# A change to a kernel

A Trainium2 kernel in raw Bass. Each change is traced through the code before it is run; then its result is given, and at the end why.

## The inputs

From the reference program:

~~~python
kernel_name = 'mk_macaron_d2_jaxref_r8_f95d7f'
~~~

The reference program's inputs, by name, type and shape:

~~~text
L0_attn_x: float32 [32, 256, 128]
L0_attn_Wq: float32 [128, 128]
L0_attn_bq: float32 [128]
L0_attn_Wd: float32 [128, 32]
L0_attn_bd: float32 [32]
L0_attn_Wu: float32 [32, 256]
L0_attn_bu: float32 [256]
L0_attn_Wo: float32 [128, 128]
L0_attn_bo: float32 [128]
L0_ffn_weight: float32 [128, 128]
L0_ffn_aux_weight1: float32 [128, 128]
L0_ffn_aux_weight2: float32 [128, 128]
L0_ffn_bias: float32 [128]
L1_attn_Q: float32 [64, 128, 16]
L1_attn_K: float32 [64, 128, 16]
L1_attn_V: float32 [64, 128, 16]
L1_attn_W: float32 [128, 64, 16]
L1_ffn_w_freq_real: float32 [128, 128]
L1_ffn_w_freq_imag: float32 [128, 128]
L1_ffn_bias: float32 [128]
~~~

## The kernel

This version passes the check below. Parts that the changes do not touch are left out, as marked.

~~~python
import concourse.bass as bass
import numpy as np
from concourse import mybir
from contextlib import ExitStack
F32 = mybir.dt.float32
F32R = mybir.dt.float32r
BF16 = mybir.dt.bfloat16
ALU = mybir.AluOpType
ACT = mybir.ActivationFunctionType
AX = mybir.AxisListType
B, T, D = 32, 256, 128
P = 128
TILES = B * T // P
BT = T // P
G = 16
GT = TILES // G
GB = B // G
GW = GT * D
H0, R = 16, 32
E0 = D // H0
H, DQ, DV = 16, 64, 64
PAIRS = H // 2
# ... lines 23 to 25 left out
SCORE_SCALE = 1.0 / D
OUT_SCALE = 1.0 / H
LEAD = 4
class Count:
# ... lines 30 to 35 left out
        return self + -n
    def __mul__(self, n):
        return Count(self.i, self.step * n, self.base * n)
# ... lines 39 to 45 stand in the diff
                f(t + lead, (t + lead) % 2)
    last = (G - LEAD) // 2
    before = []
    for stages in plan:
# ... lines 50 to 55 stand in the diff
                for lead, f in stages:
                    f(Count(i, 2, j + lead), (j + lead) % 2)
        for t in range(2 * last, G - LEAD):
            turn(stages, t)
        before = stages
    for t in range(G - LEAD, G):
        turn(before, t)
# ... lines 63 to 72 left out
def build(nc, x, Wq, bq, Wd, bd, Wu, bu, Wo, bo, W1, W2, W3, ffn_bias, Q, K, V, W, w_re, w_im, fft_bias, dft, out):
    ctx = ExitStack()
    with ctx:
        def sb(name, shape, dt=F32):
            return ctx.enter_context(nc.sbuf_tensor(name, shape, dt))
        def sem(name):
            return ctx.enter_context(nc.semaphore(name))
        x_all = sb("x_all", [P, TILES * D])
        ident = sb("ident", [P, P])
        mask = sb("mask", [P, T])
        ones_bf = sb("ones_bf", [P, 512], BF16)
        head_mask = sb("head_mask", [P, GB, P])
        wq_s = sb("wq_s", [P, D]); wd_s = sb("wd_s", [P, R]); wu_s = sb("wu_s", [R, 2 * D])
# ... lines 86 to 93 stand in the diff
        w_heads = space[:, 3 * D * H + DV * H:3 * D * H + 2 * DV * H]
        wt_s = sb("wt_s", [P, 3, D])
# ... lines 96 to 107 stand in the diff
        half_neg = sb("half_neg", [P, GT]); eps_t = sb("eps_t", [P, GT])
        bst = sb("bst", [P, 2, GT, 6]); mv = sb("mv", [P, 2, GT, 2])
        veps = sb("veps", [P, 2, GT]); rstd = sb("rstd", [P, 2, GT]); minus_1 = sb("minus_1", [P, GT])
        neg_mean = sb("neg_mean", [P, 2, GT]); shift = sb("shift", [P, 2, GT])
        act_pause = sb("act_pause", [P, 2])
        pause = sb("pause", [P, 5])
        xn = sb("xn", [P, 2, GW])
# ... lines 115 to 120 left out
        den = sb("den", [P, GT, H0]); zr = sb("zr", [P, GT, H0])
        y0 = sb("y0", [P, GT, P]); yT0 = sb("yT0", [P, GW])
        x_hi = sb("x_hi", [P, 2, T], F32R); x_lo = sb("x_lo", [P, 2, T], F32R)
        u_hi = sb("u_hi", [P, 2, 2, T], F32R); u_lo = sb("u_lo", [P, 2, 2, T], F32R)
        neg_max = sb("neg_max", [P, 2, 4]); rsum = sb("rsum", [P, 2, 4]); rinv = sb("rinv", [P, 2, 4])
        pr = sb("pr", [P, 2, 2, 3, P])
        pT = sb("pT", [P, 2, 2, 3, P])
# ... lines 128 to 137 stand in the diff
        shift_ready = sem("shift_ready"); neg_mean_ready = sem("neg_mean_ready")
        xn_ready = sem("xn_ready"); xn_act_ready = sem("xn_act_ready"); tr_done = sem("tr_done"); xT_ready = sem("xT_ready")
        mm_done = sem("mm_done"); th_ready = sem("th_ready"); x_ready = sem("x_ready")
        q_done = sem("q_done"); kv_done = sem("kv_done"); ek_ready = sem("ek_ready"); eq_ready = sem("eq_ready"); v0_ready = sem("v0_ready"); phi_ready = sem("phi_ready")
        ctx_done = sem("ctx_done"); cbd_ready = sem("cbd_ready"); nd_done = sem("nd_done")
        den_ready = sem("den_ready"); zr_ready = sem("zr_ready"); y0_ready = sem("y0_ready"); y0t_done = sem("y0t_done"); yT0_ready = sem("yT0_ready")
        u_done = sem("u_done"); uhi_ready = sem("uhi_ready"); ulo_ready = sem("ulo_ready")
        s_done = sem("s_done"); max_ready = sem("max_ready"); exp_ready = sem("exp_ready")
        rinv_ready = sem("rinv_ready"); pn_ready = sem("pn_ready"); pt_done = sem("pt_done")
        pTa_ready = sem("pTa_ready"); pTb_ready = sem("pTb_ready")
        pv_done = sem("pv_done"); y_ready = sem("y_ready")
        v_done = sem("v_done"); v_ready = sem("v_ready"); w_done = sem("w_done")
# ... lines 150 to 156 stand in the diff
            return x_all[:, bass.ds(count(b * (BT * D) + t * D), n * D)]
        LIN_Q, LIN_KV, LIN_C, LIN_N, LIN_O = 1, 2, 4, 5, 7
# ... lines 159 to 164 stand in the diff
        X_BEFORE = {FFN1: 0, LIN: G, FFN2: 2 * G, SPEC1: 3 * G, SPEC2: 4 * G + B}
        X_SOFT = 4 * G
        LN_SOFT = 4 * G
        def ln_no(phase, g):
            return g + (phase * G if phase < SPEC2 else LN_SOFT + B)
        ACT_TILES = 2
        def act_no(phase, n):
            return n - B if phase == SPEC2 else n
        V_TURN = 4
        @block.sync
# ... lines 175 to 182 stand in the diff
            sp.dma_start(w_raw, W.rearrange("d v h -> d (v h)")).then_inc(in_vw, 16)
            with sp.Fori(0, G) as i:
                g = Count(i)
                sp.wait_ge(x_ready, count(g + (X_BEFORE[SPEC2] + 1)))
                sp.dma_start(out[bass.ds(count(g * GB), GB)].rearrange("b (t p) d -> p (b t) d", p=P),
                             xg(g).rearrange("p (t d) -> p t d", d=D)).then_inc(out_done, 16)
            sp.wait_ge(out_done, 16 * G)
        @block.gpsimd
        def _(pool):
            nc.gpsimd.memset(ident[:], 0.0).then_inc(pool_step, 1)
# ... lines 193 to 205 left out
            nc.gpsimd.affine_select(out=hm, in_=hm, compare_op=ALU.is_ge, fill=0.0, base=0,
                                    pattern=[[0, GB], [-E0, H0], [0, E0]], channel_multiplier=1).then_inc(pool_step, 1)
# ... lines 208 to 214 left out
            def inv_std(n, j, w, phase=None):
# ... lines 216 to 220 left out
                if w == GT:
                    nc.gpsimd.tensor_tensor(neg_mean[:, j, :], mv[:, j, :, 0], minus_1[:], ALU.mult).then_inc(neg_mean_ready, 1)
                nc.gpsimd.tensor_tensor(veps[:, j, 0:w], mv[:, j, 0:w, 1], eps_t[:, 0:w], ALU.add).then_inc(pool_step, 1)
                pool.wait_ge(pool_step, count(n + (POOL0 + 1)))
                nc.gpsimd.tensor_tensor(rstd[:, j, 0:w], veps[:, j, 0:w], half_neg[:, 0:w], ALU.pow).then_inc(rstd_ready, 1)
                if w == GT:
                    pool.wait_ge(rstd_ready, count(n + 1))
                    pool.wait_ge(neg_mean_ready, count(act_no(phase, n) + 1))
                    nc.gpsimd.tensor_tensor(shift[:, j, :], neg_mean[:, j, :], rstd[:, j, :], ALU.mult).then_inc(shift_ready, 1)
# ... lines 230 to 232 left out
            def scale_probs(n, j):
# ... lines 234 to 237 left out
                nc.gpsimd.tensor_tensor(pr[:, j, :, 1:3, :].rearrange("p h b k -> p h (b k)"),
                                        pr[:, j, :, 1:3, :].rearrange("p h b k -> p h (b k)"),
                                        r[:, :, 1:2].to_broadcast([P, 2, 2 * P]), ALU.mult).then_inc(pn_ready, 1)
            inv_std(LN_SOFT, 0, BT)
            def batch(b, jb, first=False, last=False):
                for p in range(PAIRS):
                    scale_probs(b * PAIRS + p, p % 2)
                    if p == 1 and not last:
                        inv_std(b + (LN_SOFT + 1), 1 - jb, BT)
            batches(pool, batch)
            phases(pool, [[(3, g_inv_std(SPEC2))]])
# ... lines 249 to 304 stand in the diff
                for t in range(w):
                    last = nc.vector.bn_stats(bst[:, j, t, :], xs(t))
                last.then_inc(stats_done, 1)
                dve.wait_ge(stats_done, count(n + 1))
                nc.vector.memset(pause[:, 4:5], 0.0)
                for t in range(w):
                    last = nc.vector.bn_aggr(mv[:, j, t, :], bst[:, j, t, :])
                last.then_inc(mv_ready, 1)
            def normalise(n, xs, w, j):
                dve.wait_ge(rstd_ready, count(n + 1))
                if above_0(n - 1):
                    dve.wait_ge(tr_done, count(n - 1))
                for t in range(w):
                    last = nc.vector.tensor_scalar(xn[:, j, t * D:(t + 1) * D], xs(t), mv[:, j, t, 0:1],
# ... lines 319 to 330 stand in the diff
                    nc.vector.scalar_tensor_tensor(out=xg(g), in0=th[:, j, :], scalar=0.5, in1=xg(g),
                                                   op0=ALU.mult, op1=ALU.add).then_inc(x_ready, 1)
                return f
            def add_bank(done, base, bank):
                def f(g, j):
                    dve.wait_ge(done, count(g + (base + 1)))
                    nc.vector.tensor_tensor(xg(g), ps[:, bank(j), :], xg(g), ALU.add).then_inc(x_ready, 1)
                return f
# ... lines 339 to 350 left out
            def context_mask(g, j):
# ... lines 352 to 356 left out
                nc.vector.tensor_tensor(cbd[:, :, P:], head_mask[:].rearrange("p b (h e) -> p b h e", e=E0)[:, :, :, 0],
                                        c[:, :, P:P + 1].to_broadcast([P, GB, H0]), ALU.mult).then_inc(cbd_ready, 1)
            def z_and_y(g, j):
                dve.wait_ge(nd_done, count(g + 1))
                nc.vector.tensor_scalar(den[:], num_den[:, :, P:P + H0], Z_EPS, None, ALU.add).then_inc(den_ready, 1)
# ... lines 362 to 366 left out
                nc.vector.tensor_tensor(y0[:].rearrange("p t (h e) -> p t h e", e=E0),
                                        num_den[:, :, 0:P].rearrange("p t (h e) -> p t h e", e=E0),
                                        zr[:].unsqueeze(3).to_broadcast([P, GT, H0, E0]), ALU.mult).then_inc(y0_ready, 1)
            phases(dve, [[(4, g_stats(FFN1)), (3, g_norm(FFN1)), (0, add_tanh(0))],
# ... lines 371 to 377 stand in the diff
                normalise(b + LN_SOFT, lambda t: xb(b, t, 1), BT, j)
            def x_low(b, j):
                dve.wait_ge(xhi_ready, count(b + 1))
                nc.vector.tensor_tensor(x_lo[:, j, :], ps[:, BANK_X, 0:T], x_hi[:, j, :].bitcast(F32), ALU.subtract).then_inc(xlo_ready, 1)
            def u_low(n, j):
# ... lines 383 to 385 left out
                nc.vector.tensor_tensor(u_lo[:, j].rearrange("p h k -> p (h k)"), ps[:, BANK_U, :],
                                        u_hi[:, j].rearrange("p h k -> p (h k)").bitcast(F32), ALU.subtract).then_inc(ulo_ready, 1)
# ... lines 388 to 410 left out
                nc.vector.tensor_copy(pT[:, j].rearrange("p h b q -> p (h b q)")[:, 0:512],
                                      ps[:, BANK_T, :]).then_inc(pTa_ready, 1)
# ... lines 413 to 420 stand in the diff
            mask_scores(0, 0)
            u_low(2, 0)
            mask_scores(1, 1)
            def batch(b, jb, first=False, last=False):
                for p in range(PAIRS):
                    n, j = b * PAIRS + p, p % 2
# ... lines 427 to 442 left out
            probs_T(B * PAIRS - 1, 1)
            add_z(B - 1, 1)
# ... lines 445 to 478 stand in the diff
                    act.wait_ge(shift_ready, count(act_no(phase, n) + 1))
                    if above_0(n - 1):
                        act.wait_ge(tr_done, count(n - 1))
                    nc.scalar.copy(act_pause[:, j:j + 1], shift[:, j, 0:1])
                    for t in range(GT - ACT_TILES, GT):
                        last = nc.scalar.activation(xn[:, j, t * D:(t + 1) * D], xg(g, t, 1), ACT.Identity,
                                                    bias=shift[:, j, t:t + 1], scale=rstd[:, j, t:t + 1])
                    last.then_inc(xn_act_ready, 1)
                return f
            def xT_out(phase):
                def f(g, j):
                    act.wait_ge(tr_done, count(ln_no(phase, g) + 1))
                    if phase == LIN and (isinstance(g, Count) or g >= 2):
                        act.wait_ge(q_done, count(g - 1))
                        act.wait_ge(kv_done, count(g - 1))
                    else:
                        if above_0(g + (phase * G - 1)):
                            act.wait_ge(mm_done, count(g + (phase * G - 1)))
                    nc.scalar.copy(xT[:, j, :], ps[:, 0 if phase == LIN else j, :]).then_inc(xT_ready, 1)
                return f
            def tanh(phase, k):
                def f(g, j):
                    act.wait_ge(mm_done, count(g + (phase * G + 1)))
                    if above_0(g + (phase * G - 1)):
                        act.wait_ge(x_ready, count(g + (phase * G - 1)))
                    nc.scalar.activation(th[:, j, :], ps[:, BANK_OUT + j, :], ACT.Tanh).then_inc(th_ready, 1)
                return f
            def exp_k(g, j):
# ... lines 507 to 509 left out
                nc.scalar.activation(ek[:], kv[:, :, 0:P], ACT.Exp, bias=-1.0).then_inc(ek_ready, 1)
            def values_lin(g, j):
                if above_0(g):
                    act.wait_ge(ctx_done, count(g))
                nc.scalar.copy(vones[:, :, 0:P], kv[:, :, P:2 * P]).then_inc(v0_ready, 1)
            def exp_q(g, j):
# ... lines 516 to 518 left out
                nc.scalar.activation(eq[:], ps[:, LIN_Q, :], ACT.Exp, bias=-1.0).then_inc(eq_ready, 1)
            def y0T_out(g, j):
                act.wait_ge(y0t_done, count(g + 1))
                act.wait_ge(mm_done, count(g + G))
                nc.scalar.copy(yT0[:], ps[:, LIN_C, :]).then_inc(yT0_ready, 1)
# ... lines 524 to 530 stand in the diff
                    act.wait_ge(s_done, count(2 * PAIRS * (b - 1)))
                nc.scalar.copy(x_hi[:, j, :], ps[:, BANK_X, 0:T]).then_inc(xhi_ready, 1)
            def u_high(n, j):
# ... lines 534 to 536 left out
                nc.scalar.copy(u_hi[:, j].rearrange("p h k -> p (h k)"), ps[:, BANK_U, :]).then_inc(uhi_ready, 1)
            def exp_tile(n, j, qt):
# ... lines 539 to 545 left out
                for h in range(2):
                    at = 2 * h + qt
                    dst = pr[:, j, h, 0, :] if qt == 0 else pr[:, j, h, 1:3, :].rearrange("p b k -> p (b k)")
                    last = nc.scalar.activation(dst, ps[:, BANK_S + 2 * j + qt, h * w:(h + 1) * w], ACT.Exp,
                                                bias=neg_max[:, j, at:at + 1], scale=-1.0, accum_out=rsum[:, j, at:at + 1])
                last.then_inc(exp_ready, 1)
            def probs_T(n, j):
# ... lines 553 to 555 left out
                nc.scalar.copy(pT[:, j].rearrange("p h b q -> p (h b q)")[:, 512:768], ps[:, BANK_T + 1, 0:256]).then_inc(pTb_ready, 1)
            def values_out(b, j, c):
                act.wait_ge(v_done, count(4 * b + (c + 1)))
                if c == 0:
                    if above_0(PAIRS * (b - 1)):
                        act.wait_ge(pv_done, count(PAIRS * (b - 1)))
                nc.scalar.copy(vv[:, j, c % 2, 512 * (c // 2):512 * (c // 2) + 512], ps[:, BANK_X, :]).then_inc(v_ready, 1)
            def y_out(b, jb, p):
                act.wait_ge(pv_done, count(b * PAIRS + (p + 1)))
                if p == 0:
# ... lines 566 to 572 stand in the diff
            exp_tile(0, 0, 0)
            exp_tile(0, 0, 1)
            for c in range(4):
                values_out(0, 0, c)
            def batch(b, jb, first=False, last=False):
                for p in range(PAIRS):
                    n, j = b * PAIRS + p, p % 2
# ... lines 580 to 596 left out
            probs_T(B * PAIRS - 1, 1)
            y_out(B - 1, 1, PAIRS - 1)
            phases(act, [[(2, xT_out(SPEC2)), (3, act_norm(SPEC2))]])
        @block.tensor
        def _(pe):
# ... lines 602 to 650 stand in the diff
                    pe.wait_ge(xn_ready, count(ln_no(phase, g) + 1))
                    pe.wait_ge(xn_act_ready, count(n + 1))
                    if phase == LIN or isinstance(g, int) and g == 0:
                        if above_0(n):
                            pe.wait_ge(xT_ready, count(n))
                    elif above_0(n - 1):
                        pe.wait_ge(xT_ready, count(n - 1))
                    if phase == FFN2 and isinstance(g, int) and g == 1:
                        pe.wait_ge(phi_ready, 2 * G)
                    for t in range(GT):
# ... lines 661 to 666 stand in the diff
                    if phase == FFN2 and isinstance(g, int) and g == 0:
                        pe.wait_ge(y0_ready, G)
# ... lines 669 to 675 stand in the diff
                    last.then_inc(mm_done, 1)
                return f
            def keys_values(g, j):
                pe.wait_ge(xT_ready, count(g + (G + 1)))
# ... lines 680 to 688 stand in the diff
                last.then_inc(kv_done, 1)
# ... lines 690 to 696 stand in the diff
                if above_0(g):
                    pe.wait_ge(yT0_ready, count(g))
                for b in range(GB):
                    for t in range(BT):
                        last = mm(ps[:, LIN_C, b * 2 * P:b * 2 * P + P + 1], phk[:, b * BT + t, :], vones[:, b * BT + t, :],
                                  start=(t == 0), stop=(t == BT - 1))
                last.then_inc(ctx_done, 1)
            def lin_outputs(g, j):
                pe.wait_ge(cbd_ready, count(g + 1))
                pe.wait_ge(phi_ready, count(2 * g + 2))
                if isinstance(g, int) and g == 0:
                    pe.wait_ge(th_ready, G)
                if above_0(g):
                    pe.wait_ge(y0_ready, count(g))
                for t in range(GT):
                    last = mm(num_den[:, t, 0:P + H0], phq[:, j, t * P:(t + 1) * P], cbd[:, t // BT, :],
                              start=True, stop=True, skip_group_check=True)
                last.then_inc(nd_done, 1)
            def y0_transpose(g, j):
                pe.wait_ge(y0_ready, count(g + 1))
                for t in range(GT):
                    last = tr(ps[:, LIN_C, t * P:(t + 1) * P], y0[:, t, :], ident[:])
                last.then_inc(y0t_done, 1)
# ... lines 720 to 726 stand in the diff
                last.then_inc(mm_done, 1)
            phases(pe, [[(2, transpose(FFN1)), (1, product(FFN1, wc[:], FFN_B, th_ready, 0))],
# ... lines 729 to 735 stand in the diff
                    last = tr(ps[:, BANK_X, t * P:(t + 1) * P], xn[:, j, t * D:(t + 1) * D], ident[:])
                last.then_inc(tr_done, 1)
# ... lines 738 to 745 left out
            def scores(n, jb, j):
# ... lines 747 to 754 left out
                mm(o, xl, uh, start=False, stop=True, skip_group_check=True).then_inc(s_done, 1)
# ... lines 756 to 773 left out
            def values(b, j, c):
                at = slice(512 * (c // 2), 512 * (c // 2) + 512)
# ... lines 776 to 778 left out
                mm(ps[:, BANK_X, :], x_lo[:, j, tok], v_hi[:, at], start=False, stop=True, skip_group_check=True).then_inc(v_done, 1)
            def products(n, p, jb, j):
                pe.wait_ge(pTa_ready, count(n + 1))
                pe.wait_ge(pTb_ready, count(n + 1))
                for kt in range(BT):
                    for k in range(2):
                        h = 2 * p + k
                        last = mm(y_bank[k * DV:(k + 1) * DV, kt * P:T], vv[:, jb, kt, h * DV:(h + 1) * DV],
                                  pT[:, j, k, 0:2, :] if kt == 0 else pT[:, j, k, 2, :], start=(kt == 0), stop=(kt == 1),
                                  skip_group_check=True)
                last.then_inc(pv_done, 1)
            def project_out(b, j):
                pe.wait_ge(y_ready, count(PAIRS * (b + 1)))
                for t in range(BT):
                    for p in range(PAIRS):
# ... lines 794 to 801 stand in the diff
            u_product(1, 1, 0, 1)
            scores(0, 0, 0)
# ... lines 804 to 859 left out
    args.append(nc.dram_tensor("dft", (D, 3 * D), F32, kind="ExternalInput").ap())
# ... lines 861 to 864 left out
~~~

## The check

Each version is built for the chip and then run in the instruction-level simulator with its race detector on. The run must end, and the outputs must be finite and agree with the reference within bounds. A version can fail by a data race, a semaphore race, a deadlock, NaN or inf, wrong values, a read of memory that it has not written, or a refusal by the build. The simulator fills memory that was never written with NaN and refuses most reads of bytes that still belong to an earlier tile.

## Change 1, to the kernel above

~~~diff
--- before.py
+++ after.py
@@ -39,7 +39,7 @@
     __rmul__ = __mul__
 def count(n):
     return n.i * n.step + n.base if isinstance(n, Count) else n
-def phases(eng, plan):
+def phases(eng, plan, early=None):
     def turn(stages, t):
         for lead, f in stages:
             if 0 <= t + lead < G:
@@ -50,6 +50,8 @@
         for t in range(-LEAD, 2):
             if t < 0:
                 turn(before, G + t)
+            if t == 0 and early and not before:
+                early()
             turn(stages, t)
         with eng.Fori(1, last) as i:
             for j in range(2):
@@ -86,8 +88,8 @@
         bd_s = sb("bd_s", [R, 1]); wo_s = sb("wo_s", [P, D])
         w123_s = sb("w123_s", [P, 3, D]); wre_s = sb("wre_s", [P, D]); wim_s = sb("wim_s", [P, D])
         dft_s = sb("dft_s", [P, 3, D])
-        rows = sb("rows", [1, 4 * D + 2 * D])
-        BQ, BFFN, BFFT, BO, BU = 0, D, 2 * D, 3 * D, 4 * D
+        rows = sb("rows", [1, 6 * D])
+        BQ, FFN_B, FFT_B, BO_B, KV_B = 0, D, 2 * D, 3 * D, 4 * D
         space = sb("space", [P, 2 * BT * H * DV + 2 * PAIRS * T])
         q_raw, k_raw, v_raw = (space[0:DQ, k * D * H:(k + 1) * D * H] for k in range(3))
         w_raw = space[:, 3 * D * H:3 * D * H + DV * H]
@@ -96,12 +98,9 @@
         w23 = sb("w23", [P, D]); wc = sb("wc", [P, D])
         wkv = sb("wkv", [P, 2 * D])
         abT = sb("abT", [P, 2, D]); circ = sb("circ", [P, D])
-        bias_bf = sb("bias_bf", [P, 4, 512], BF16)
-        biasq_bf = sb("biasq_bf", [P, P], BF16)
-        FFN_B, FFT_B, BO_B, KV_B = range(4)
+        bias_bf = sb("bias_bf", [P, 6 * D], BF16)
         kvrow = sb("kvrow", [1, 2 * D])
-        rest = sb("rest", [1, 2, 512])
-        bwide = sb("bwide", [1, 5, 512])
+        rest = sb("rest", [1, 2, 4 * D])
         g_hi = sb("g_hi", [P, H, D], F32R); g_lo = sb("g_lo", [P, H, D], F32R)
         v_hi = sb("v_hi", [P, H * DV], F32R); v_lo = sb("v_lo", [P, H * DV], F32R)
         wz = sb("wz", [P, PAIRS, D])
@@ -128,10 +127,10 @@
         vv = space[:, 0:2 * BT * H * DV].rearrange("p (r t n) -> p r t n", r=2, t=BT)
         yT = space[:, 2 * BT * H * DV:].rearrange("p (r a t) -> p r a t", r=2, a=PAIRS)
         ps = ctx.enter_context(nc.psum_tensor("ps", [P, 8, 512], F32))
-        in_first = sem("in_first"); in_rest = sem("in_rest")
-        in_small = sem("in_small"); in_qk = sem("in_qk"); in_vw = sem("in_vw")
+        in_x = sem("in_x"); in_ffn = sem("in_ffn")
+        in_small = sem("in_small"); in_bias = sem("in_bias"); in_qk = sem("in_qk"); in_vw = sem("in_vw")
         pool_const = sem("pool_const");
-        su_pe = sem("su_pe"); su_ev = sem("su_ev"); su_row = sem("su_row"); su_x = sem("su_x")
+        su_pe = sem("su_pe"); su_ev = sem("su_ev"); su_row = sem("su_row"); bias_ready = sem("bias_ready")
         su_hi = sem("su_hi"); su_lo = sem("su_lo"); w_heads_ready = sem("w_heads_ready")
         stats_done = sem("stats_done"); mv_ready = sem("mv_ready")
         pool_step = sem("pool_step"); rstd_ready = sem("rstd_ready")
@@ -150,7 +149,8 @@
         xhi_ready = sem("xhi_ready"); xlo_ready = sem("xlo_ready")
         out_done = sem("out_done")
         block = ctx.enter_context(nc.Block())
-        SMALL_LOADS = 16
+        FFN_LOADS, SMALL_LOADS, BIAS_LOADS = 3, 8, 5
+        X_LOADS = (0, 2, 5, G)
         def xg(g, t=0, n=GT):
             return x_all[:, bass.ds(count(g * GW + t * D), n * D)]
         def xb(b, t=0, n=BT):
@@ -159,6 +159,7 @@
         kv = ps[:, LIN_KV:LIN_KV + 2, :].rearrange("p b (t n) -> p (b t) n", n=2 * P)
         num_den = ps[:, LIN_N:LIN_N + 2, :].rearrange("p b (t n) -> p (b t) n", n=2 * P)
         BANK_OUT = 5
+        V_BANKS, W_BANKS = (4, 7), (0, 6)
         BANK_U, BANK_S, BANK_X, BANK_T = 0, 1, 5, 6
         y_bank = ps[:, BANK_T + 1, 512 - T:512]
         FFN1, LIN, FFN2, SPEC1, SPEC2 = range(5)
@@ -175,8 +176,10 @@
         def _(sp):
             def tiles_of(a, b0, b1):
                 return a[b0:b1].rearrange("b (t p) d -> p (b t) d", p=P)
-            sp.dma_start(x_all[:, 0:2 * GW].rearrange("p (t d) -> p t d", d=D), tiles_of(x, 0, 2 * GB)).then_inc(in_first, 16)
-            sp.dma_start(x_all[:, 2 * GW:].rearrange("p (t d) -> p t d", d=D), tiles_of(x, 2 * GB, B)).then_inc(in_rest, 16)
+            for k, w in enumerate((W1, W2, W3)):
+                sp.dma_start(w123_s[:, k, :], w).then_inc(in_ffn, 16)
+            for g0, g1 in zip(X_LOADS, X_LOADS[1:]):
+                sp.dma_start(x_all[:, g0 * GW:g1 * GW].rearrange("p (t d) -> p t d", d=D), tiles_of(x, g0 * GB, g1 * GB)).then_inc(in_x, 16)
             sp.dma_start(q_raw, Q.rearrange("q d h -> q (d h)")).then_inc(in_qk, 16)
             sp.dma_start(k_raw, K.rearrange("q d h -> q (d h)")).then_inc(in_qk, 16)
             sp.dma_start(v_raw, V.rearrange("q d h -> q (d h)")).then_inc(in_vw, 16)
@@ -249,56 +252,36 @@
         @block.vector
         def _(dve):
             nc.vector.memset(bias_bf[:], 0.0)
-            nc.vector.memset(biasq_bf[:], 0.0)
             nc.vector.memset(kvrow[:], 0.0)
-            dve.wait_ge(in_small, 16 * SMALL_LOADS)
-            row = [0]
+            steps = [0]
             def rowstep(ins):
-                row[0] += 1
+                steps[0] += 1
                 ins.then_inc(su_row, 1)
-                dve.wait_ge(su_row, count(row[0]))
-            def rep(dst, at, n, times):
-                src = rows[0:1, at:at + n].unsqueeze(1).to_broadcast([1, times, n])
-                return nc.vector.tensor_copy(dst.rearrange("p (a n) -> p a n", a=times), src)
-            rowstep(rep(bwide[:, FFN_B, :], BFFN, D, 4))
-            rowstep(rep(bwide[:, FFT_B, :], BFFT, D, 4))
-            rowstep(nc.vector.tensor_scalar(bwide[:, FFT_B, :], bwide[:, FFT_B, :], 0.5, None, ALU.mult))
-            rowstep(rep(bwide[:, BO_B, :], BO, D, 4))
-            dve.wait_ge(su_pe, 3)
-            bu_kv = rows[0:1, BU:BU + 2 * D].rearrange("p (h s e) -> p s h e", s=2, e=E0)
-            for s in range(2):
-                rowstep(nc.vector.tensor_tensor(kvrow[:, s * D:(s + 1) * D].rearrange("p (h e) -> p h e", e=E0),
-                                                ps[0:1, 4, s * D:(s + 1) * D].rearrange("p (h e) -> p h e", e=E0),
-                                                bu_kv[:, s], ALU.add))
-            rowstep(nc.vector.tensor_scalar(kvrow[:, 0:D], kvrow[:, 0:D], 1.0, None, ALU.add))
-            rowstep(nc.vector.tensor_copy(bwide[:, KV_B, :].rearrange("p (a n) -> p a n", a=2),
-                                          kvrow[:].unsqueeze(1).to_broadcast([1, 2, 2 * D])))
-            rowstep(nc.vector.tensor_scalar(bwide[:, 4, 0:D], rows[:, BQ:BQ + D], 1.0, None, ALU.add))
-            for i in range(5):
-                n = 512 if i < 4 else D
-                dst = bias_bf[:, i, :] if i < 4 else biasq_bf[:]
-                cur = bwide[:, i, 0:n]
+                dve.wait_ge(su_row, count(steps[0]))
+            def split(cur, at, n):
                 for part in range(3):
-                    piece = dst[32 * part:32 * part + 1, 0:n]
+                    piece = bias_bf[32 * part:32 * part + 1, at:at + n]
                     rowstep(nc.vector.tensor_copy(piece, cur))
                     if part < 2:
                         nxt = rest[:, part, 0:n]
                         rowstep(nc.vector.tensor_copy(nxt, piece))
                         rowstep(nc.vector.tensor_tensor(nxt, cur, nxt, ALU.subtract))
                         cur = nxt
-            nc.vector.memset(kvrow[:, 0:1], 0.0).then_inc(su_x, 1)
-            def big_lo():
-                for i in range(4):
-                    dve.wait_ge(su_hi, count(i + 1))
-                    nc.vector.scalar_tensor_tensor(out=g_lo[:, 4 * i:4 * i + 4, :].rearrange("p h d -> p (h d)"),
-                                                   in0=ps[:, i % 4, :], scalar=SCORE_SCALE,
-                                                   in1=g_hi[:, 4 * i:4 * i + 4, :].rearrange("p h d -> p (h d)").bitcast(F32),
-                                                   op0=ALU.mult, op1=ALU.subtract).then_inc(su_lo, 1)
-                for i in range(2):
-                    dve.wait_ge(su_hi, count(4 + i + 1))
-                    nc.vector.tensor_tensor(v_lo[:, 512 * i:512 * i + 512], ps[:, 4 + i, :],
-                                            v_hi[:, 512 * i:512 * i + 512].bitcast(F32), ALU.subtract).then_inc(su_lo, 1)
-            big_lo()
+            dve.wait_ge(in_bias, 16 * BIAS_LOADS)
+            nc.vector.tensor_scalar(rows[:, BQ:BQ + D], rows[:, BQ:BQ + D], 1.0, None, ALU.add)
+            rowstep(nc.vector.tensor_scalar(rows[:, FFT_B:FFT_B + D], rows[:, FFT_B:FFT_B + D], 0.5, None, ALU.mult))
+            split(rows[:, 0:4 * D], 0, 4 * D)
+            nc.vector.memset(kvrow[:, 0:1], 0.0).then_inc(bias_ready, 1)
+            def bias_of_keys_values():
+                dve.wait_ge(su_pe, 5)
+                bu_kv = rows[0:1, KV_B:KV_B + 2 * D].rearrange("p (h s e) -> p s h e", s=2, e=E0)
+                for s in range(2):
+                    rowstep(nc.vector.tensor_tensor(kvrow[:, s * D:(s + 1) * D].rearrange("p (h e) -> p h e", e=E0),
+                                                    ps[0:1, 7, s * D:(s + 1) * D].rearrange("p (h e) -> p h e", e=E0),
+                                                    bu_kv[:, s], ALU.add))
+                rowstep(nc.vector.tensor_scalar(kvrow[:, 0:D], kvrow[:, 0:D], 1.0, None, ALU.add))
+                split(kvrow[:], KV_B, 2 * D)
+                nc.vector.memset(rest[:, 0, 0:1], 0.0).then_inc(bias_ready, 1)
             def stats(n, xs, w, j, x_at):
                 if above_0(x_at):
                     dve.wait_ge(x_ready, count(x_at))
@@ -319,12 +302,14 @@
                                                    rstd[:, j, t:t + 1], ALU.subtract, ALU.mult)
                 last.then_inc(xn_ready, 1)
             def g_stats(phase):
-                return lambda g, j: stats(ln_no(phase, g), lambda t: xg(g, t, 1), GT, j,
-                                          {FFN1: 0, SPEC2: X_BEFORE[SPEC2]}.get(phase, g + ((phase - 1) * G + 1)))
+                def f(g, j):
+                    if phase == FFN1 and isinstance(g, int) and g in X_LOADS:
+                        dve.wait_ge(in_x, 16 * (X_LOADS.index(g) + 1))
+                    stats(ln_no(phase, g), lambda t: xg(g, t, 1), GT, j,
+                          {FFN1: 0, SPEC2: X_BEFORE[SPEC2]}.get(phase, g + ((phase - 1) * G + 1)))
+                return f
             def g_norm(phase):
                 return lambda g, j: normalise(ln_no(phase, g), lambda t: xg(g, t, 1), GT - ACT_TILES, j)
-            dve.wait_ge(in_first, 16)
-            dve.wait_ge(in_rest, 16)
             def add_tanh(k):
                 def f(g, j):
                     dve.wait_ge(th_ready, count(g + (k * G + 1)))
@@ -371,7 +356,8 @@
                          [(2, g_norm(LIN)), (0, z_and_y), (3, g_stats(LIN)), (1, phi_k), (1, phi_q),
                           (0, add_bank(mm_done, G, lambda j: LIN_O)), (1, context_mask)],
                          [(4, g_stats(FFN2)), (3, g_norm(FFN2)), (0, add_tanh(1))],
-                         [(0, add_bank(mm_done, 3 * G, lambda j: BANK_OUT + j)), (4, g_stats(SPEC1)), (3, g_norm(SPEC1))]])
+                         [(0, add_bank(mm_done, 3 * G, lambda j: BANK_OUT + j)), (4, g_stats(SPEC1)), (3, g_norm(SPEC1))]],
+                   early=bias_of_keys_values)
             def ln_soft_stats(b, j):
                 stats(b + LN_SOFT, lambda t: xb(b, t, 1), BT, j, 4 * G)
             def ln_soft_norm(b, j):
@@ -413,8 +399,20 @@
             def add_z(b, j):
                 dve.wait_ge(w_done, count(b + 1))
                 nc.vector.tensor_tensor(xb(b), ps[:, BANK_X, 0:BT * D], xb(b), ALU.add).then_inc(x_ready, 1)
+            def low_parts():
+                for i in range(4):
+                    dve.wait_ge(su_hi, count(i + 1))
+                    nc.vector.scalar_tensor_tensor(out=g_lo[:, 4 * i:4 * i + 4, :].rearrange("p h d -> p (h d)"),
+                                                   in0=ps[:, i % 4, :], scalar=SCORE_SCALE,
+                                                   in1=g_hi[:, 4 * i:4 * i + 4, :].rearrange("p h d -> p (h d)").bitcast(F32),
+                                                   op0=ALU.mult, op1=ALU.subtract).then_inc(su_lo, 1)
+                for i in range(2):
+                    dve.wait_ge(su_hi, count(4 + i + 1))
+                    nc.vector.tensor_tensor(v_lo[:, 512 * i:512 * i + 512], ps[:, V_BANKS[i], :],
+                                            v_hi[:, 512 * i:512 * i + 512].bitcast(F32), ALU.subtract).then_inc(su_lo, 1)
             ln_soft_stats(0, 0)
             ln_soft_norm(0, 0)
+            low_parts()
             x_low(0, 0)
             u_low(0, 0)
             u_low(1, 1)
@@ -445,34 +443,38 @@
             phases(dve, [[(0, add_bank(mm_done, 4 * G, lambda j: BANK_OUT + j)), (4, g_stats(SPEC2)), (3, g_norm(SPEC2))]])
         @block.scalar
         def _(act):
-            for dst, src in ((w123_s[:, 0, :], W1), (w123_s[:, 1, :], W2), (w123_s[:, 2, :], W3), (wd_s[:], Wd),
-                             (wu_s[:], Wu), (wre_s[:], w_re), (wim_s[:], w_im),
-                             (dft_s[:].rearrange("p a d -> p (a d)"), dft), (wq_s[:], Wq), (wo_s[:], Wo),
-                             (bd_s[:], bd.unsqueeze(1)), (rows[:, BQ:BQ + D], bq.unsqueeze(0)),
-                             (rows[:, BFFN:BFFN + D], ffn_bias.unsqueeze(0)), (rows[:, BFFT:BFFT + D], fft_bias.unsqueeze(0)),
-                             (rows[:, BO:BO + D], bo.unsqueeze(0)), (rows[:, BU:BU + 2 * D], bu.unsqueeze(0))):
-                act.dma_start(dst, src).then_inc(in_small, 16)
+            for done, dst, src in ((in_bias, rows[:, FFN_B:FFN_B + D], ffn_bias.unsqueeze(0)), (in_bias, rows[:, BQ:BQ + D], bq.unsqueeze(0)),
+                                   (in_bias, rows[:, FFT_B:FFT_B + D], fft_bias.unsqueeze(0)),
+                                   (in_bias, rows[:, BO_B:BO_B + D], bo.unsqueeze(0)), (in_bias, rows[:, KV_B:KV_B + 2 * D], bu.unsqueeze(0)),
+                                   (in_small, bd_s[:], bd.unsqueeze(1)), (in_small, wd_s[:], Wd), (in_small, wu_s[:], Wu),
+                                   (in_small, wq_s[:], Wq), (in_small, wo_s[:], Wo), (in_small, wre_s[:], w_re),
+                                   (in_small, wim_s[:], w_im), (in_small, dft_s[:].rearrange("p a d -> p (a d)"), dft)):
+                act.dma_start(dst, src).then_inc(done, 16)
             act.wait_ge(su_pe, 1)
-            nc.scalar.copy(wt_s[:, 0:2, :].rearrange("p a d -> p (a d)"), ps[:, 0, 0:2 * D])
-            nc.scalar.copy(wt_s[0:R, 2, :], ps[0:R, 0, 2 * D:3 * D]).then_inc(su_ev, 1)
+            nc.scalar.copy(wt_s[:, 0:2, :].rearrange("p a d -> p (a d)"), ps[:, 0, 0:2 * D]).then_inc(su_ev, 1)
             act.wait_ge(su_pe, 2)
-            nc.scalar.copy(abT[:, 0, :], ps[:, 1, 0:D])
-            nc.scalar.mul(abT[:, 1, :], ps[:, 2, 0:D], -1.0).then_inc(su_ev, 1)
+            nc.scalar.copy(w23[:], ps[:, 2, 0:D]).then_inc(su_ev, 1)
             act.wait_ge(su_pe, 3)
-            nc.scalar.copy(w23[:], ps[:, 3, 0:D])
-            nc.scalar.copy(wkv[:], ps[:, 3, D:3 * D]).then_inc(su_ev, 1)
-            act.wait_ge(su_pe, 4)
-            nc.scalar.copy(wc[:], ps[:, 5, 0:D])
-            nc.scalar.mul(circ[:], ps[:, 6, 0:D], 0.5 / D).then_inc(su_ev, 1)
-            for i in range(4):
-                act.wait_ge(su_pe, count(5 + i))
-                nc.scalar.mul(g_hi[:, 4 * i:4 * i + 4, :].rearrange("p h d -> p (h d)"), ps[:, i, :], SCORE_SCALE).then_inc(su_hi, 1)
-            for i in range(2):
-                act.wait_ge(su_pe, count(9 + i))
-                nc.scalar.copy(v_hi[:, 512 * i:512 * i + 512], ps[:, 4 + i, :]).then_inc(su_hi, 1)
-            for i in range(2):
-                act.wait_ge(su_pe, count(11 + i))
-                nc.scalar.mul(wz[:, 4 * i:4 * i + 4, :].rearrange("p h d -> p (h d)"), ps[:, 6 + i, :], OUT_SCALE).then_inc(su_ev, 1)
+            nc.scalar.copy(wc[:], ps[:, 3, 0:D]).then_inc(su_ev, 1)
+            def small_out():
+                act.wait_ge(su_pe, 4)
+                nc.scalar.copy(wt_s[0:R, 2, :], ps[0:R, 2, 0:D])
+                nc.scalar.copy(abT[:, 0, :], ps[:, 3, 0:D])
+                nc.scalar.mul(abT[:, 1, :], ps[:, 3, D:2 * D], -1.0).then_inc(su_ev, 1)
+                act.wait_ge(su_pe, 5)
+                nc.scalar.copy(wkv[:], ps[:, 4, 0:2 * D])
+                nc.scalar.mul(circ[:], ps[:, 2, D:2 * D], 0.5 / D).then_inc(su_ev, 1)
+            def high_parts():
+                for i in range(4):
+                    act.wait_ge(su_pe, count(6 + i))
+                    nc.scalar.mul(g_hi[:, 4 * i:4 * i + 4, :].rearrange("p h d -> p (h d)"), ps[:, i, :], SCORE_SCALE).then_inc(su_hi, 1)
+                for i in range(2):
+                    act.wait_ge(su_pe, count(10 + i))
+                    nc.scalar.copy(v_hi[:, 512 * i:512 * i + 512], ps[:, V_BANKS[i], :]).then_inc(su_hi, 1)
+            def w_out():
+                for i in range(2):
+                    act.wait_ge(su_pe, count(12 + i))
+                    nc.scalar.mul(wz[:, 4 * i:4 * i + 4, :].rearrange("p h d -> p (h d)"), ps[:, W_BANKS[i], :], OUT_SCALE).then_inc(su_ev, 1)
             def act_norm(phase):
                 def f(g, j):
                     n = ln_no(phase, g)
@@ -524,7 +526,8 @@
             phases(act, [[(2, xT_out(FFN1)), (3, act_norm(FFN1)), (1, tanh(FFN1, 0))],
                          [(2, act_norm(LIN)), (1, exp_k), (0, y0T_out), (1, values_lin), (1, exp_q), (2, xT_out(LIN))],
                          [(2, xT_out(FFN2)), (3, act_norm(FFN2)), (1, tanh(FFN2, 1))],
-                         [(2, xT_out(SPEC1)), (3, act_norm(SPEC1))]])
+                         [(2, xT_out(SPEC1)), (3, act_norm(SPEC1))]],
+                   early=small_out)
             def x_high(b, j):
                 act.wait_ge(tr_done, count(b + (LN_SOFT + 1)))
                 if above_0(2 * PAIRS * (b - 1)):
@@ -566,7 +569,9 @@
                     if above_0(b - 1):
                         act.wait_ge(w_done, count(b - 1))
                 nc.scalar.copy(yT[:, jb, p, :], y_bank).then_inc(y_ready, 1)
+            high_parts()
             x_high(0, 0)
+            w_out()
             u_high(0, 0)
             u_high(1, 1)
             u_high(2, 0)
@@ -602,49 +607,51 @@
             mm, tr = nc.tensor.matmul, nc.tensor.transpose
             wu_kv = wu_s[:].rearrange("r (h s e) -> r s h e", s=2, e=E0)
             pe.wait_ge(pool_const, 3)
-            pe.wait_ge(in_small, 16 * SMALL_LOADS)
+            pe.wait_ge(in_ffn, 16 * FFN_LOADS)
             tr(ps[:, 0, 0:D], w123_s[:, 0, :], ident[:])
-            tr(ps[:, 0, D:2 * D], w123_s[:, 1, :], ident[:])
-            tr(ps[0:R, 0, 2 * D:3 * D], wd_s[:], ident[:]).then_inc(su_pe, 1)
-            cos, sin, nsin = (dft_s[:, k, :] for k in range(3))
-            mm(ps[:, 1, 0:D], wre_s[:], cos, start=True, stop=False, skip_group_check=True)
-            mm(ps[:, 1, 0:D], wim_s[:], sin, start=False, stop=True, skip_group_check=True)
-            mm(ps[:, 2, 0:D], wim_s[:], cos, start=True, stop=False, skip_group_check=True)
-            mm(ps[:, 2, 0:D], wre_s[:], nsin, start=False, stop=True, skip_group_check=True).then_inc(su_pe, 1)
+            tr(ps[:, 0, D:2 * D], w123_s[:, 1, :], ident[:]).then_inc(su_pe, 1)
             pe.wait_ge(su_ev, 1)
-            mm(ps[:, 3, 0:D], wt_s[:, 1, :], w123_s[:, 2, :], start=True, stop=True)
-            for s in range(2):
-                mm(ps[:, 3, (1 + s) * D:(2 + s) * D], wt_s[0:R, 2, :], wu_kv[:, s], start=True, stop=True)
-            for s in range(2):
-                last = mm(ps[0:1, 4, s * D:(s + 1) * D], bd_s[:], wu_kv[:, s], start=True, stop=True)
-            last.then_inc(su_pe, 1)
+            mm(ps[:, 2, 0:D], wt_s[:, 1, :], w123_s[:, 2, :], start=True, stop=True).then_inc(su_pe, 1)
+            pe.wait_ge(su_ev, 2)
+            mm(ps[:, 3, 0:D], wt_s[:, 0, :], w23[:], start=True, stop=True).then_inc(su_pe, 1)
             pe.wait_ge(su_ev, 3)
-            mm(ps[:, 5, 0:D], wt_s[:, 0, :], w23[:], start=True, stop=True)
-            mm(ps[:, 6, 0:D], abT[:, 0, :], cos, start=True, stop=False, skip_group_check=True)
-            mm(ps[:, 6, 0:D], abT[:, 1, :], sin, start=False, stop=True, skip_group_check=True).then_inc(su_pe, 1)
-            pe.wait_ge(in_qk, 32)
-            q_h = q_raw.rearrange("q (d h) -> q h d", h=H)
-            k_h = k_raw.rearrange("q (d h) -> q h d", h=H)
-            for h in range(H):
-                last = mm(ps[:, h // 4, (h % 4) * D:(h % 4 + 1) * D], k_h[:, h, :], q_h[:, h, :], start=True, stop=True)
-                if h % 4 == 3:
-                    last.then_inc(su_pe, 1)
-            pe.wait_ge(in_vw, 32)
-            pe.wait_ge(su_ev, 4)
-            pe.wait_ge(su_row, 6)
-            v_h = v_raw.rearrange("v (d h) -> v h d", h=H)
-            for h in range(H):
-                last = tr(ps[:, 4 + h // 8, (h % 8) * DV:(h % 8 + 1) * DV], v_h[:, h, :], ident[0:DV, 0:DV])
-                if h % 8 == 7:
-                    last.then_inc(su_pe, 1)
-            pe.wait_ge(w_heads_ready, 1)
-            for p in range(PAIRS):
-                last = tr(ps[:, 6 + p // 4, (p % 4) * D:(p % 4 + 1) * D], w_heads[:, p * P:(p + 1) * P], ident[:])
-                if p % 4 == 3:
-                    last.then_inc(su_pe, 1)
-            pe.wait_ge(su_lo, 6)
-            pe.wait_ge(su_ev, 6)
-            pe.wait_ge(su_x, 1)
+            pe.wait_ge(bias_ready, 1)
+            def small_products():
+                pe.wait_ge(in_small, 16 * SMALL_LOADS)
+                tr(ps[0:R, 2, 0:D], wd_s[:], ident[:])
+                cos, sin, nsin = (dft_s[:, k, :] for k in range(3))
+                mm(ps[:, 3, 0:D], wre_s[:], cos, start=True, stop=False, skip_group_check=True)
+                mm(ps[:, 3, 0:D], wim_s[:], sin, start=False, stop=True, skip_group_check=True)
+                mm(ps[:, 3, D:2 * D], wim_s[:], cos, start=True, stop=False, skip_group_check=True)
+                mm(ps[:, 3, D:2 * D], wre_s[:], nsin, start=False, stop=True, skip_group_check=True).then_inc(su_pe, 1)
+                pe.wait_ge(su_ev, 4)
+                for s in range(2):
+                    mm(ps[:, 4, s * D:(s + 1) * D], wt_s[0:R, 2, :], wu_kv[:, s], start=True, stop=True)
+                for s in range(2):
+                    mm(ps[0:1, 7, s * D:(s + 1) * D], bd_s[:], wu_kv[:, s], start=True, stop=True)
+                mm(ps[:, 2, D:2 * D], abT[:, 0, :], cos, start=True, stop=False, skip_group_check=True)
+                mm(ps[:, 2, D:2 * D], abT[:, 1, :], sin, start=False, stop=True, skip_group_check=True).then_inc(su_pe, 1)
+            def soft_weights():
+                pe.wait_ge(in_qk, 32)
+                q_h = q_raw.rearrange("q (d h) -> q h d", h=H)
+                k_h = k_raw.rearrange("q (d h) -> q h d", h=H)
+                for h in range(H):
+                    last = mm(ps[:, h // 4, (h % 4) * D:(h % 4 + 1) * D], k_h[:, h, :], q_h[:, h, :], start=True, stop=True)
+                    if h % 4 == 3:
+                        last.then_inc(su_pe, 1)
+                pe.wait_ge(in_vw, 32)
+                v_h = v_raw.rearrange("v (d h) -> v h d", h=H)
+                for h in range(H):
+                    last = tr(ps[:, V_BANKS[h // 8], (h % 8) * DV:(h % 8 + 1) * DV], v_h[:, h, :], ident[0:DV, 0:DV])
+                    if h % 8 == 7:
+                        last.then_inc(su_pe, 1)
+            def out_weights():
+                pe.wait_ge(w_heads_ready, 1)
+                pe.wait_ge(su_lo, 1)
+                for p in range(PAIRS):
+                    last = tr(ps[:, W_BANKS[p // 4], (p % 4) * D:(p % 4 + 1) * D], w_heads[:, p * P:(p + 1) * P], ident[:])
+                    if p % 4 == 3:
+                        last.then_inc(su_pe, 1)
             def transpose(phase):
                 def f(g, j):
                     n = g + phase * G
@@ -661,6 +668,8 @@
                         last = tr(ps[:, 0 if phase == LIN else j, t * P:(t + 1) * P], xn[:, j, t * D:(t + 1) * D], ident[:])
                     last.then_inc(tr_done, 1)
                 return f
+            def bias_rows(at, n):
+                return bias_bf[:, at:at + n].unsqueeze(1).to_broadcast([P, 512 // n, n])
             def product(phase, w, bias, freed, before):
                 def f(g, j):
                     pe.wait_ge(xT_ready, count(g + (phase * G + 1)))
@@ -669,7 +678,8 @@
                     if above_0(g + (before - 1)):
                         pe.wait_ge(freed, count(g + (before - 1)))
                     bank = ps[:, BANK_OUT + j, :]
-                    mm(bank, ones_bf[:, 0:P], bias_bf[:, bias, :], start=True, stop=False, skip_group_check=True)
+                    mm(bank.rearrange("p (t d) -> p t d", d=D), ones_bf[:, 0:P], bias_rows(bias, D), start=True, stop=False,
+                       skip_group_check=True)
                     for t in range(GT):
                         last = mm(bank[:, t * D:(t + 1) * D], xT[:, j, t * P:(t + 1) * P], w, start=False, stop=True,
                                   skip_group_check=True)
@@ -680,9 +690,13 @@
                 if above_0(g):
                     pe.wait_ge(v0_ready, count(g))
                     pe.wait_ge(phi_ready, count(2 * g - 1))
+                if isinstance(g, int) and g == 0:
+                    pe.wait_ge(su_ev, 5)
+                    pe.wait_ge(bias_ready, 2)
                 for k in range(2):
                     bank = ps[:, LIN_KV + k, :]
-                    mm(bank, ones_bf[:, 0:P], bias_bf[:, KV_B, :], start=True, stop=False, skip_group_check=True)
+                    mm(bank.rearrange("p (t d) -> p t d", d=2 * D), ones_bf[:, 0:P], bias_rows(KV_B, 2 * D), start=True, stop=False,
+                       skip_group_check=True)
                     for t in range(2):
                         last = mm(bank[:, t * 2 * D:(t + 1) * 2 * D], xT[:, j, (2 * k + t) * P:(2 * k + t + 1) * P],
                                   wkv[:], start=False, stop=True, skip_group_check=True)
@@ -690,7 +704,7 @@
             def queries(g, j):
                 if above_0(2 * g):
                     pe.wait_ge(phi_ready, count(2 * g))
-                mm(ps[:, LIN_Q, :], biasq_bf[:], ones_bf[:], start=True, stop=False, skip_group_check=True)
+                mm(ps[:, LIN_Q, :], bias_bf[:, BQ:BQ + D], ones_bf[:], start=True, stop=False, skip_group_check=True)
                 mm(ps[:, LIN_Q, :], wq_s[:], xT[:, j, :], start=False, stop=True, skip_group_check=True).then_inc(q_done, 1)
             def lin_context(g, j):
                 pe.wait_ge(phi_ready, count(2 * g + 1))
@@ -720,7 +734,8 @@
             def lin_project_out(g, j):
                 pe.wait_ge(yT0_ready, count(g + 1))
                 pe.wait_ge(x_ready, count(g + G))
-                mm(ps[:, LIN_O, :], ones_bf[:, 0:P], bias_bf[:, BO_B, :], start=True, stop=False, skip_group_check=True)
+                mm(ps[:, LIN_O, :].rearrange("p (t d) -> p t d", d=D), ones_bf[:, 0:P], bias_rows(BO_B, D), start=True, stop=False,
+                   skip_group_check=True)
                 for t in range(GT):
                     last = mm(ps[:, LIN_O, t * D:(t + 1) * D], yT0[:, t * P:(t + 1) * P], wo_s[:], start=False, stop=True,
                               skip_group_check=True)
@@ -729,7 +744,8 @@
                         [(0, lin_outputs), (1, keys_values), (0, y0_transpose), (1, queries), (0, lin_project_out),
                          (1, lin_context), (2, transpose(LIN))],
                         [(2, transpose(FFN2)), (1, product(FFN2, wc[:], FFN_B, th_ready, G))],
-                        [(2, transpose(SPEC1)), (1, product(SPEC1, circ[:], FFT_B, x_ready, 3 * G))]])
+                        [(2, transpose(SPEC1)), (1, product(SPEC1, circ[:], FFT_B, x_ready, 3 * G))]],
+                   early=small_products)
             def x_transpose(b, j):
                 pe.wait_ge(xn_ready, count(b + (LN_SOFT + 1)))
                 for t in range(BT):
@@ -794,8 +810,12 @@
                         last = mm(ps[:, BANK_X, t * D:(t + 1) * D], yT[:, j, p, t * P:(t + 1) * P], wz[:, p, :],
                                   start=(p == 0), stop=(p == PAIRS - 1))
                 last.then_inc(w_done, 1)
+            soft_weights()
             pe.wait_ge(x_ready, 4 * G)
             x_transpose(0, 0)
+            out_weights()
+            pe.wait_ge(su_lo, 6)
+            pe.wait_ge(su_ev, 7)
             pe.wait_ge(xlo_ready, 1)
             u_product(0, 0, 0, 0)
             pe.wait_ge(ulo_ready, 1)
~~~

### Trace

1. The diff, hunk by hunk.
   - `phases` gains `early`, called once at t == 0 of the first plan entry.
   - `rows` keeps 6·D columns. `bias_bf` becomes [P, 6·D]; `biasq_bf` and `bwide` go; `rest` stays 512 wide.
   - Semaphores: `in_first`/`in_rest` become `in_x`; `in_ffn`, `in_bias` and `bias_ready` are new; `su_x` goes.
   - `X_LOADS = (0, 2, 5, G)`, `V_BANKS = (4, 7)`, `W_BANKS = (0, 6)`.
   - Sync: three weight loads on `in_ffn`, then three x loads on `in_x`.
   - Vector: bias split shortened, `bias_of_keys_values` moved to `early`, `g_stats` waits on `in_x`, `low_parts` moved after the first softmax norm.
   - Scalar: loads reordered; `small_out`, `high_parts` and `w_out` become functions.
   - Tensor: `small_products`, `soft_weights`, `out_weights` and `bias_rows` are added, with new waits in `keys_values`.

2. Where `early` fires. For the first entry `before` is [], so `not before` holds, and `t == 0` picks the turn; later entries have a non-empty `before`. By then TensorE has issued transposes 0 and 1 and product 0; Scalar has issued norms 0 to 2, xT 0 and 1, and tanh 0; Vector has issued stats 0 to 3 and norms 0 to 2. Can the three wait in a ring? TensorE's transposes 0 and 1 need norms 0 and 1, already issued. `small_products` raises `su_pe` to 4, Scalar answers with `su_ev` 4, and TensorE raises `su_pe` to 5, which Scalar and Vector await. Nothing in that chain needs a turn at t ≥ 0 in the printed lines, so there is no ring.

3. Banks in `small_products`. FFN1 uses banks 0 and 1 for transposes and 5 and 6 for products. The new writes go to 2, 3, 4 and 7. The earlier contents of 2 (`w23`) and 3 (`wc`) are read before `pe.wait_ge(su_ev, 3)` passes. The second writes into bank 2, columns D:2D, follow `pe.wait_ge(su_ev, 4)`, raised by the last of Scalar's three reads. Each start group in bank 3 ends before the next begins, so cleared written-bits lose no partial sum. Bank 7 is read by Vector before `bias_ready` 2, and `keys_values(0)` waits for 2 before any LIN_O write.

4. Bias values. `BQ, FFN_B, FFT_B, BO_B` sit at 0, D, 2D, 3D; `split(rows[:, 0:4 * D], 0, 4 * D)` covers them, with +1 on bq and 0.5 on fft. The +1 has no increment of its own, but the next Vector instruction has one and is awaited; the queue is strict FIFO and another Vector instruction lies between. Its result is read after that wait. `KV_B` = 4D spans 2D, ending at 6D, the full width. `bias_rows(bias, D)` gives [P, 4, 128] and `bias_rows(KV_B, 2 * D)` gives [P, 2, 256]: each 512 columns, one bank. The stride-0 repeat is only in an SBUF moving operand. `queries` uses 128 columns as stationary. Values agree with the old rows.

5. First reads of weights. `wc` is covered for product 0 by xT_ready plus `act`'s program order behind the `su_ev` 3 copy, and TensorE waits `su_ev` 3 itself. `wkv` and `circ` are raised by `su_ev` 5, awaited in `keys_values` at g = 0 as an int (t = -1, lead 1). `wq_s` and `wo_s` follow the `in_small` wait for 8·16 = 128; the list holds 8 `in_small` and 5 `in_bias` entries, matching the constants. `in_ffn` waits for 48, all three loads.

6. `soft_weights` overwrites banks 0 to 3, 4 and 7 after SPEC1. Product 15 waited on the last `xT_ready`, so banks 0 and 1 have been read. The LIN banks were read before x_ready counts that SPEC1 products await. `out_weights` writes bank 0 after `su_lo` 1, which follows `su_hi` 1, and bank 6 after `pe.wait_ge(x_ready, 4 * G)`. The totals are `su_pe` 5+4+2+2 = 13 and `su_ev` 5+2 = 7; the waits name `6 + i`, `10 + i`, `12 + i` and 7, which agree. Scalar runs high_parts, x_high, w_out; TensorE runs x_transpose, then out_weights: each increment is reachable.

7. The x loads. Before, Vector waited for `in_first` 16 and `in_rest` 16, one semaphore per load. Now three DMAs are issued back to back on sync, each with `.then_inc(in_x, 16)`, and no wait stands between them:
   - load 0: columns 0 to 2·512
   - load 1: 1024 to 2560
   - load 2: 2560 to 8192.

   Vector waits with `dve.wait_ge(in_x, 16 * (X_LOADS.index(g) + 1))`: g = 0 for 16, g = 2 for 32, g = 5 for 48. All these g are ints (t = -4, -2, 1), so the waits are emitted.

8. Does `in_x >= 16` mean load 0 has landed? The Trainium skill's DMA page states that each of up to 16 engines posts its own +1 on finishing, that completion is not FIFO per issuing engine, and that two DMAs in flight on one semaphore can fill each other's counts. A slow engine may owe load 0's sixteenth increment while a fast one has already posted for load 1. The sum then reaches 16 with part of `x_all[:, 0:1024]` stale. The wait for 32 has the same fault against load 2. Only 48 is the full sum.

9. Does another line order them? The sync queue goes straight on to `q_raw`. TensorE's `in_ffn` wait says nothing about x, and no other printed wait precedes `stats(0)`. Ring order holds per engine, not across the sixteen. The other shared load semaphores (`in_ffn`, `in_bias`, `in_small`, `in_qk` at 32, `in_vw` at 32, `out_done` at 16·G) are awaited only at their totals on the printed lines, so `in_x` alone is awaited part-way.

10. Weighing. Deadlock, bank reuse and bias values close on the lines above. The fault left is the wait on `in_x` for 16, and then for 32, which increments of different in-flight loads can meet. It is structural and comes at Vector's first statistics, so a race detector should report it there as a semaphore race. The following stale read of `x_all` would be its consequence. The doubt is whether the detector treats loads from one queue as completing in order. The forecast is a semaphore race.

Verdict before the run: it fails with a semaphore race (chance of passing: 17 in 100).

### Result

The version failed with a semaphore race.

~~~text
SemaphoreRace: DVE (I-870) waits for semaphore $100 in_x >= 16, which can be met by SP (I-55) (incremented it to 16) and also by SP (I-57) (incremented it to 48): on hardware the wait may pass after either.
~~~

## Trying a fix

Step 8 found this fault. The message names its first instance: DVE's `in_x >= 16`, met by SP's I-55 or by I-57, which takes the shared count to 48. Here each x load gets its own completion count; separate semaphores also mend the 32 wait and keep all loads in flight.

~~~diff
--- before.py
+++ after.py
@@ -128,5 +128,5 @@
         yT = space[:, 2 * BT * H * DV:].rearrange("p (r a t) -> p r a t", r=2, a=PAIRS)
         ps = ctx.enter_context(nc.psum_tensor("ps", [P, 8, 512], F32))
-        in_x = sem("in_x"); in_ffn = sem("in_ffn")
+        in_x = [sem(f"in_x{k}") for k in range(3)]; in_ffn = sem("in_ffn")
         in_small = sem("in_small"); in_bias = sem("in_bias"); in_qk = sem("in_qk"); in_vw = sem("in_vw")
         pool_const = sem("pool_const");
@@ -179,6 +179,6 @@
             for k, w in enumerate((W1, W2, W3)):
                 sp.dma_start(w123_s[:, k, :], w).then_inc(in_ffn, 16)
-            for g0, g1 in zip(X_LOADS, X_LOADS[1:]):
-                sp.dma_start(x_all[:, g0 * GW:g1 * GW].rearrange("p (t d) -> p t d", d=D), tiles_of(x, g0 * GB, g1 * GB)).then_inc(in_x, 16)
+            for done, g0, g1 in zip(in_x, X_LOADS, X_LOADS[1:]):
+                sp.dma_start(x_all[:, g0 * GW:g1 * GW].rearrange("p (t d) -> p t d", d=D), tiles_of(x, g0 * GB, g1 * GB)).then_inc(done, 16)
             sp.dma_start(q_raw, Q.rearrange("q d h -> q (d h)")).then_inc(in_qk, 16)
             sp.dma_start(k_raw, K.rearrange("q d h -> q (d h)")).then_inc(in_qk, 16)
@@ -305,5 +305,5 @@
                 def f(g, j):
                     if phase == FFN1 and isinstance(g, int) and g in X_LOADS:
-                        dve.wait_ge(in_x, 16 * (X_LOADS.index(g) + 1))
+                        dve.wait_ge(in_x[X_LOADS.index(g)], 16)
                     stats(ln_no(phase, g), lambda t: xg(g, t, 1), GT, j,
                           {FFN1: 0, SPEC2: X_BEFORE[SPEC2]}.get(phase, g + ((phase - 1) * G + 1)))
~~~

Each x load now raises its own semaphore to 16, and Vector awaits it at g = 0, 2 or 5, before the first statistics over those columns; no other load can fill that count. Two semaphores are added, which should fit. The main risk is a fault in the moved setup, in the bank reuse or the early calls, which the first message hid. The traced orders there hold on the printed lines, so a pass is likely. Chance of passing: 85 in 100.

The patched version passed the check.

The patched version passed, with each x load and its wait on one semaphore at that load's whole total of 16; it was not run on a chip. This cures the fault. The patch adds no wait between the loads and keeps the split and the staged waits; it gives up only two more semaphores. The list, the increments and the wait were tested together, so none of the three edits is proven alone.

## Why change 1 failed

The deciding rule is in the Trainium skill's DMA page: each engine posts its own +1, completion is not FIFO per issuing engine, and two DMAs in flight on one semaphore can satisfy a wait before the first has landed. That page reports stale partitions seen on trn2, so `bn_stats` could read stale parts of `x_all`; no run shows that here. Before the change, `in_first` and `in_rest` each served one load.

The trace in hindsight. The forecast was right. One clause of step 9 is false as written: Vector's waits for `in_bias` and `su_row` do stand before `stats(0)`, but neither says anything about x, so the conclusion holds. Steps 7 and 8 decided it, and they rest on printed lines. Step 9 correctly set `in_x` apart from the load semaphores that are awaited only at their totals. The result settles step 10's doubt: the checker does not take loads from one queue as completing in order. The wait for 32, the second instance that step 8 named, is gone from the patched version. That version's pass also fits the closings of steps 2 to 6 in the simulator; it settles nothing about the chip. Step 6's claim that the LIN banks had been read rests partly on `phi_k` and `phi_q`, whose bodies are left out.

To carry over. When several DMAs that raise one semaphore can be in flight together, whether or not they are parts of one load, check each wait on that semaphore. A wait that leaves out increments that may already be in flight does not show which DMA has landed. An increment left out is harmless when it is ordered after the wait, or after the increments that the wait counts.
